# A change to a kernel

A Trainium2 kernel in Tile for eight cores. Each change is traced through the code before it is run; then its result is given, and at the end why.

## The inputs

From the reference program:

~~~python
kernel_name = 'mk_xattn_ffn_d1_seqx_r8_ecbbb5'
~~~

The reference program's inputs, by name, type and shape, before any split over the cores:

~~~text
x: bfloat16 [64, 128, 128]
ctx_768: bfloat16 [64, 77, 96]
L0_xattn_Wq: bfloat16 [128, 1024]
L0_xattn_Wk: bfloat16 [96, 1024]
L0_xattn_Wv: bfloat16 [96, 1024]
L0_xattn_Wo: bfloat16 [1024, 128]
L0_xattn_bo: bfloat16 [128]
L0_ffn_w_gate: bfloat16 [512, 128]
L0_ffn_w_up: bfloat16 [512, 128]
L0_ffn_w_down: bfloat16 [128, 512]
~~~

## The kernel

This version passes the check below.

~~~python
import concourse.bass as bass
import concourse.replica_groups as rg
from concourse import mybir
from concourse.masks import make_identity
BF = mybir.dt.bfloat16
F16 = mybir.dt.float16
F32 = mybir.dt.float32
I32 = mybir.dt.int32
ALU = mybir.AluOpType
ACTF = mybir.ActivationFunctionType
AX = mybir.AxisListType
ET = mybir.EngineType
ALL = ("core_a", "core_b", "hbm")
G = 4
NK = 77
LIMIT = 1e25
RND = 1536.0
def input_shard_spec():
    return {"x": (ALL, None, None), "ctx_768": (ALL, None, None)}
def peer(arm, logical):
    node = arm.node_id_4
    dst = rg.logical_to_physical_core_id(logical % 128, node)
    a = rg.CoreAddress.from_physical(dst)
    return a.pnc, a.rid, rg.get_dma_mask_from_physical(arm.pa.phys, dst)
def arrivals(arm):
    base, node = arm.logical - arm.logical % 8, arm.node_id_4
    me = rg.logical_to_physical_core_id(base % 128, node)
    return sum(
        rg.get_dma_mask_from_physical(rg.logical_to_physical_core_id((base + r) % 128, node), me).bit_count()
        for r in range(1, 8)
    )
def kernel(tc, ins, outs):
    nc = tc.nc
    out = outs[0]
    V, A, P, T, S = nc.vector, nc.scalar, nc.gpsimd, nc.tensor, nc.sync
    from contextlib import ExitStack
    with ExitStack() as es:
        cst = es.enter_context(tc.sbuf_pool(name="cst", bufs=1))
        wk = es.enter_context(tc.sbuf_pool(name="wk", bufs=3))
        ps = es.enter_context(tc.psum_pool(name="ps", bufs=2))
        recv = [cst.tile([128, 7, 256], BF, name=f"recv{g}") for g in range(G)]
        x_sb = cst.tile([128, G, 2, 128], BF, name="x_sb")
        ctx_sb = cst.tile([128, 5, 96], BF, name="ctx_sb")
        wq_sb = cst.tile([128, 1024], BF, name="wq_sb")
        wk_sb = cst.tile([128, 1024], BF, name="wk_sb")
        wv_sb = cst.tile([128, 1024], BF, name="wv_sb")
        wo_sb = cst.tile([128, 8, 128], BF, name="wo_sb")
        bo_sb = cst.tile([128, 128], BF, name="bo_sb")
        wf_sb = cst.tile([128, 3, 512], BF, name="wf_sb")
        x_v = ins["x"].rearrange("(g b) t d -> g (b t) d", g=G).rearrange("g (p j) d -> p g j d", j=2)
        c_v = ins["ctx_768"].rearrange("b k c -> (b k) c")
        S.dma_start(out=x_sb[:, 0:1], in_=x_v[:, 0:1])
        A.dma_start(out=ctx_sb[:, 0:4], in_=c_v[0:512].rearrange("(c p) d -> p c d", p=128))
        A.dma_start(out=ctx_sb[0:104, 4], in_=c_v[512:616])
        S.dma_start(out=wk_sb[0:96], in_=ins["L0_xattn_Wk"][:, :])
        S.dma_start(out=x_sb[:, 1:G], in_=x_v[:, 1:G])
        S.dma_start(out=wq_sb[:], in_=ins["L0_xattn_Wq"][:, :])
        A.dma_start(out=wv_sb[0:96], in_=ins["L0_xattn_Wv"][:, :])
        S.dma_start(out=wo_sb[:], in_=ins["L0_xattn_Wo"].rearrange("(c p) o -> p c o", p=128))
        S.dma_start(out=bo_sb[:], in_=ins["L0_xattn_bo"].rearrange("(o d) -> o d", o=1).to_broadcast([128, 128]))
        S.dma_start(out=wf_sb[:, 0], in_=ins["L0_ffn_w_gate"].rearrange("(p c) d -> p (c d)", c=4))
        S.dma_start(out=wf_sb[:, 1], in_=ins["L0_ffn_w_up"].rearrange("(p c) d -> p (c d)", c=4))
        S.dma_start(out=wf_sb[:, 2], in_=ins["L0_ffn_w_down"][:, :])
        idb = cst.tile([128, 128], BF, name="idb")
        make_identity(nc, idb[:])
        idh = cst.tile([128, 128], F16, name="idh")
        one0 = cst.tile([128, 128], BF, name="one0")
        V.memset(one0[:], 1.0)
        onef = cst.tile([128, 128], F32, name="onef")
        P.memset(onef[:], 1.0)
        avg = cst.tile([128, 128], BF, name="avg")
        V.memset(avg[:], 1.0 / 128)
        mhalf = cst.tile([128, G, 2], F32, name="mhalf")
        V.memset(mhalf[:], -0.5)
        wake = cst.tile([128, 1], F32, name="wake")
        A.activation(wake[:], one0[:, 0:1], ACTF.Exp)
        xnT = cst.tile([128, G, 256], BF, name="xnT")
        ctxT = cst.tile([128, 616], BF, name="ctxT")
        V.memset(wk_sb[96:128], 0.0)
        V.memset(wv_sb[96:128], 0.0)
        V.memset(ctxT[96:128], 0.0)
        QT = cst.tile([128, G, 8, 256], BF, name="QT")
        KT = cst.tile([128, G, 8, 154], BF, name="KT")
        VV = cst.tile([128, 8, 16, 66], BF, name="VV")
        V.memset(VV[64:128, 0:2], 0.0)
        ptb = [cst.tile([128, 2, 4, 128], BF, name=f"ptb{i}") for i in range(3)]
        V.memset(ptb[0][64:128], 0.0)
        P.memset(ptb[1][64:128], 0.0)
        P.memset(ptb[2][64:128], 0.0)
        P.memset(VV[64:128, 2], 0.0)
        P.memset(VV[0:NK, 0:3, :, 64:65], 1.0)
        P.tensor_copy(idh[:], idb[:])
        den = cst.tile([128, 8, 2, 2, 4], F32, name="den")
        x1 = cst.tile([128, G, 2, 128], F32, name="x1")
        wgu = cst.tile([128, 2, 512], BF, name="wgu")
        wd = cst.tile([128, 4, 128], BF, name="wd")
        xo = cst.tile([128, G, 256], BF, name="xo")
        ot = cst.tile([128, G, 8, 2, 2, 64], BF, name="ot")
        mv1 = cst.tile([128, G, 2, 2], F32, name="mv1")
        rs1 = cst.tile([128, G, 2], F32, name="rs1")
        nb1 = cst.tile([128, G, 2], F32, name="nb1")
        def evac(eng, dst, src):
            if eng is A:
                A.copy(dst, src)
            else:
                V.tensor_copy(dst, src)
        def stats(dst, src, nm):
            st = wk.tile([128, 2, 6], F32, name=f"st_{nm}", tag="st")
            for j in range(2):
                V.bn_stats(st[:, j], src[:, j])
            for j in range(2):
                V.bn_aggr(dst[:, j], st[:, j])
        st1 = cst.tile([128, G, 2, 6], F32, name="st1")
        def ln1_stats(g):
            for j in range(2):
                V.bn_stats(st1[:, g, j], x_sb[:, g, j])
            for j in range(2):
                V.bn_aggr(mv1[:, g, j], st1[:, g, j])
        def ln1_rstd(gs):
            V.tensor_scalar(rs1[:, gs], mv1[:, gs, :, 1], 1e-5, None, ALU.add)
            P.tensor_tensor(rs1[:, gs], rs1[:, gs], mhalf[:, gs], ALU.pow)
        def ln1_shift(gs):
            V.scalar_tensor_tensor(nb1[:, gs], mv1[:, gs, :, 0], -1.0, rs1[:, gs], ALU.mult, ALU.mult)
        xns = {}
        def ln1_apply(g, eng):
            xn = wk.tile([128, 2, 128], BF, name=f"xn{g}", tag="xn")
            for j in range(2):
                if eng is V:
                    V.tensor_scalar(xn[:, j], x_sb[:, g, j], mv1[:, g, j, 0:1], rs1[:, g, j:j + 1], ALU.subtract, ALU.mult)
                    continue
                eng.tensor_scalar(xn[:, j], x_sb[:, g, j], rs1[:, g, j:j + 1], nb1[:, g, j:j + 1], ALU.mult, ALU.add)
            xns[g] = xn
        def ln1_t(g):
            xn = xns.pop(g)
            pt = ps.tile([128, 2, 128], BF, name=f"xt{g}", tag="sm", bufs=3)
            for j in range(2):
                T.transpose(pt[:, j], xn[:, j], idb[:])
            V.tensor_copy(xnT[:, g], pt[:].rearrange("p j t -> p (j t)"))
        def ctx_t():
            pt = ps.tile([96, 616], BF, name="ctxT_ps", tag="sm", bufs=3)
            for c in range(5):
                n = 128 if c < 4 else 104
                T.transpose(pt[:, c * 128:c * 128 + n], ctx_sb[0:n, c], idb[0:n, 0:n])
            A.copy(ctxT[0:96], pt[:])
        def qt(g, c, eng):
            pq = ps.tile([128, 2, 256], F32, name=f"q{g}{c}", tag="sm", bufs=3)
            for i in range(2):
                T.matmul(pq[:, i], wq_sb[:, bass.ts(2 * c + i, 128)], xnT[:, g], start=True, stop=True)
            evac(eng, QT[:, g, 2 * c:2 * c + 2], pq[:])
        def kt(g, c, eng):
            n = 3 if c < 2 else 2
            pk = ps.tile([128, 3, 154], F32, name=f"k{g}{c}", tag="sm", bufs=3)
            for i in range(n):
                T.matmul(pk[:, i], wk_sb[:, bass.ts(3 * c + i, 128)], ctxT[:, g * 154:(g + 1) * 154], start=True, stop=True)
            evac(eng, KT[:, g, 3 * c:3 * c + n], pk[:, 0:n])
        def vv(b, i, eng):
            pv = ps.tile([NK, 512], F32, name=f"v{b}{i}", tag="sm", bufs=3)
            T.matmul(pv[:], ctxT[:, b * NK:(b + 1) * NK], wv_sb[:, bass.ts(i, 512)], start=True, stop=True)
            evac(eng, VV[0:NK, b, 8 * i:8 * i + 8, 0:64], pv[:].rearrange("k (h d) -> k h d", d=64))
        pts, ons, pTs = {}, {}, {}
        sps, oks = {}, {}
        def scores(n):
            b, c = divmod(n, 2)
            g, hb = divmod(b, 2)
            sp = [ps.tile([NK, 4, 128], F32, name=f"s{n}{s}", tag="s", bufs=3) for s in range(2)]
            for i in range(4):
                for s in range(2):
                    pr = 4 * c + i
                    rows = slice(64 * s, 64 * s + 64)
                    T.matmul(
                        sp[s][:, i].rearrange("k (j p) -> k j p", j=2),
                        KT[rows, g, pr, hb * NK:(hb + 1) * NK],
                        QT[rows, g, pr].rearrange("d (j h p) -> d j h p", j=2, h=2)[:, :, hb],
                        start=True, stop=True,
                    )
            sps[n] = sp
        def expo(n, s):
            A.activation(ptb[n % 3][0:NK, s], sps[n][s][:], ACTF.Exp, scale=0.125)
        def heads_mm(n, s):
            b, c = divmod(n, 2)
            pt = ptb[n % 3]
            o = ps.tile([128, 4, 65], F32, name=f"o{n}{s}", tag="o", bufs=2)
            for i in range(4):
                T.matmul(o[:, i], pt[:, s, i], VV[:, b, 2 * (4 * c + i) + s, 0:65], start=True, stop=True)
            V.reciprocal(den[:, b, c, s], o[:, :, 64])
            oks[n, s] = o
        def heads_norm(n, s, eng=V):
            b, c = divmod(n, 2)
            o = oks.pop((n, s))
            if c == 0 and s == 0:
                ons[b] = wk.tile([128, 2, 4, 2, 64], BF, name=f"on{b}", tag="on")
            if eng is A:
                for i in range(4):
                    A.mul(ons[b][:, c, i, s], o[:, i, 0:64], den[:, b, c, s, i:i + 1])
            else:
                eng.tensor_tensor(
                    ons[b][:, c, :, s], o[:, :, 0:64],
                    den[:, b, c, s].unsqueeze(2).to_broadcast([128, 4, 64]), ALU.mult,
                )
            if c == 1 and s == 1 and b < 7:
                g, hb = divmod(b, 2)
                ob = ons.pop(b)
                for j in range(2):
                    S.dma_start_transpose(
                        out=ot[:, g, :, j, hb],
                        in_=ob[64 * j:64 * j + 64].rearrange("p c i s d -> p (c i s d)"),
                    )
        def last_t(c):
            pt = ps.tile([128, 4, 128], BF, name=f"ot_ps{c}", tag="sm", bufs=3)
            for i in range(4):
                T.transpose(pt[:, i], ons[7][:, c, i].rearrange("p s d -> p (s d)"), idb[:])
            A.copy(ot[:, 3, 4 * c:4 * c + 4, :, 1], pt[:].rearrange("p i (j t) -> p i j t", j=2))
        xb = cst.tile([128, 2, 2, 128], F32, name="xb")
        def bias(g):
            for j in range(2):
                P.tensor_tensor(xb[:, g, j], x_sb[:, g, j], bo_sb[:], ALU.add)
        ys = {}
        def wo_mm(g, j):
            if j == 0:
                ys[g] = ps.tile([128, 2, 128], F32, name=f"y{g}", tag="sm", bufs=3)
            if g >= 2:
                T.matmul(ys[g][:, j], idb[:], x_sb[:, g, j], start=True, stop=False)
                T.matmul(ys[g][:, j], avg[:], bo_sb[:], start=False, stop=False)
            for pr in range(8):
                T.matmul(ys[g][:, j], ot[:, g, pr, j].rearrange("p h t -> p (h t)"), wo_sb[:, pr], start=pr == 0 and g < 2, stop=pr == 7)
        def wo_add(g):
            if g < 2:
                V.tensor_tensor(x1[:, g], ys[g][:], xb[:, g], ALU.add)
            else:
                A.copy(x1[:, g], ys[g][:])
        asum = cst.tile([128, 3], F32, name="asum")
        wm = cst.tile([128, 4], F32, name="wm")
        wr = cst.tile([128, 3], F32, name="wr")
        wc = cst.tile([128, 4], F32, name="wc")
        t1s = []
        wa = cst.tile([128, 3, 512], BF, name="wa")
        sgn = cst.tile([128, 2], BF, name="sgn")
        P.memset(sgn[:, 0:1], 2.0)
        P.memset(sgn[:, 1:2], -1.0)
        def ternary_abs(w):
            P.tensor_scalar(wa[:, w], wf_sb[:, w], 0.0, None, ALU.max)
        def ternary_sum():
            msum = ps.tile([128, 3], F32, name="wsum", tag="sm", bufs=3)
            for w in range(3):
                for c in range(4):
                    T.matmul(msum[:, w:w + 1], wa[:, w, bass.ts(c, 128)], sgn[:, 0:1], start=c == 0, stop=False)
                    T.matmul(msum[:, w:w + 1], wf_sb[:, w, bass.ts(c, 128)], sgn[:, 1:2], start=False, stop=c == 3)
            V.tensor_copy(asum[:], msum[:])
        def ternary_mean():
            msum = ps.tile([128, 3], F32, name="msum", tag="sm", bufs=3)
            T.matmul(msum[:], onef[:], asum[:], start=True, stop=True)
            V.tensor_scalar(wm[:, 0:3], msum[:], 1.0 / 65536, 1e-5, ALU.mult, ALU.max)
        def ternary_mean2():
            V.reciprocal(wr[:], wm[:, 0:3])
            P.tensor_tensor(wm[:, 3:4], wm[:, 1:2], wm[:, 2:3], ALU.mult)
            P.tensor_scalar(wc[:, 0:4], wm[:, 0:4], 1.0 / 127, 0.0, ALU.mult, ALU.add)
            P.tensor_scalar(wc[:, 1:2], wr[:, 1:2], 1e-5, 0.0, ALU.mult, ALU.add)
        def ternary_scaled():
            for w in range(3):
                t1 = wk.tile([128, 512], F16, name=f"t1{w}", tag="t1")
                P.tensor_scalar(t1[:], wf_sb[:, w], wr[:, w:w + 1], RND, ALU.mult, ALU.add)
                t1s.append(t1)
        def ternary_clip(w):
            V.tensor_scalar(t1s[w][:], t1s[w][:], RND + 1.0, RND - 1.0, ALU.min, ALU.max)
        def ternary_b(w):
            t1 = t1s[w]
            pw = ps.tile([128, 4, 128], F16, name=f"pw{w}", tag="sm", bufs=3)
            for c in range(4):
                src = t1[:, bass.ts(c, 128)] if w < 2 else t1[:].rearrange("o (p c) -> o c p", c=4)[:, c]
                T.transpose(pw[:, c], src, idh[:])
            dst = wgu[:, w] if w < 2 else wd[:].rearrange("p c o -> p (c o)")
            A.activation(dst, pw[:].rearrange("p c o -> p (c o)"), ACTF.Copy, bias=-RND)
        mv2 = cst.tile([128, G, 2, 2], F32, name="mv2")
        st2 = cst.tile([128, G, 2, 6], F32, name="st2")
        rs2 = cst.tile([128, G, 2], F32, name="rs2")
        c2 = cst.tile([128, G, 2, 128], F32, name="c2")
        am2 = cst.tile([128, G, 2], F32, name="am2")
        ri2 = cst.tile([128, G, 2], F32, name="ri2")
        f2 = cst.tile([128, G, 2], F32, name="f2")
        dq2 = cst.tile([128, G, 3, 2], F32, name="dq2")
        q2 = cst.tile([128, 8, 128], F16, name="q2")
        qT2 = cst.tile([128, 8, 128], BF, name="qT2")
        sg2 = cst.tile([128, 3, 512], F32, name="sg2")
        h2 = cst.tile([128, 3, 512], F32, name="h2")
        ah2 = cst.tile([128, 8], F32, name="ah2")
        th2 = cst.tile([128, 8], F32, name="th2")
        fh2 = cst.tile([128, 8], F32, name="fh2")
        dh2 = cst.tile([128, 8], F32, name="dh2")
        hq2 = cst.tile([128, 3, 512], F16, name="hq2")
        def ln2_stats(g):
            def stat():
                for j in range(2):
                    V.bn_stats(st2[:, g, j], x1[:, g, j])
            def aggr():
                for j in range(2):
                    V.bn_aggr(mv2[:, g, j], st2[:, g, j])
            def centre():
                for j in range(2):
                    if g < 3:
                        P.tensor_scalar(c2[:, g, j], x1[:, g, j], -1.0, mv2[:, g, j, 0:1], ALU.mult, ALU.add)
                    else:
                        A.activation(c2[:, g, j], x1[:, g, j], ACTF.Identity, scale=-1.0, bias=mv2[:, g, j, 0:1])
            return [stat, aggr, centre]
        def ln2_scales(g0, g1):
            gs, n = slice(g0, g1), g1 - g0
            def eps():
                V.tensor_scalar(rs2[:, gs], mv2[:, gs, :, 1], 1e-5, None, ALU.add)
                P.tensor_tensor(rs2[:, gs], rs2[:, gs], mhalf[:, gs], ALU.pow)
            def amax():
                V.tensor_reduce(am2[:, gs], c2[:, gs], AX.X, ALU.max, apply_absolute_value=True)
            def scale():
                V.tensor_tensor(am2[:, gs], am2[:, gs], rs2[:, gs], ALU.mult)
            def floor():
                V.tensor_scalar(am2[:, gs], am2[:, gs], 1e-5, None, ALU.max)
            def recip():
                V.reciprocal(ri2[:, gs], am2[:, gs])
            def factor():
                V.scalar_tensor_tensor(f2[:, gs], ri2[:, gs], -127.0, rs2[:, gs], ALU.mult, ALU.mult)
            def dequant():
                for g in range(g0, g1):
                    P.tensor_tensor(
                        dq2[:, g, 0:2], am2[:, g].unsqueeze(1).to_broadcast([128, 2, 2]),
                        wc[:, 0:4:3].unsqueeze(2).to_broadcast([128, 2, 2]), ALU.mult,
                    )
                    P.tensor_tensor(dq2[:, g, 2], ri2[:, g], wc[:, 1:2].to_broadcast([128, 2]), ALU.mult)
            return [eps, amax, scale, floor, recip, factor, dequant]
        def ln2(g):
            st, sc = ln2_stats(g), ln2_scales(g, g + 1)
            return [*st, *sc]
        qTs, pus, sgs, hTs = {}, {}, {}, {}
        def quant_x(t):
            g, j = divmod(t, 2)
            P.tensor_scalar(q2[:, t], c2[:, g, j], f2[:, g, j:j + 1], RND, ALU.mult, ALU.add)
        def codes_t(t, eng=A):
            pq = ps.tile([128, 128], F16, name=f"pq{t}", tag="sm", bufs=3)
            T.transpose(pq[:], q2[:, t], idh[:])
            if eng is A:
                A.activation(qT2[:, t], pq[:], ACTF.Copy, bias=-RND)
            else:
                V.tensor_scalar(qT2[:, t], pq[:], -RND, None, ALU.add)
        def gate_up(t, again=False):
            g, j = divmod(t, 2)
            nm, tag, bufs = (f"{t}r", "sm", 3) if again else (f"{t}", "s", 3)
            pg = ps.tile([128, 512], F32, name=f"pg{nm}", tag=tag, bufs=bufs)
            T.matmul(pg[:], qT2[:, t], wgu[:, 0], start=True, stop=True)
            if t not in pus:
                pus[t] = ps.tile([128, 512], F32, name=f"pu{nm}", tag=tag, bufs=bufs)
            T.matmul(pus[t][:], qT2[:, t], wgu[:, 1], start=True, stop=True)
            A.activation(sg2[:, t % 3], pg[:], ACTF.Silu, scale=dq2[:, g, 0, j:j + 1])
        def hid_mul(t):
            V.tensor_tensor(h2[:, t % 3], sg2[:, t % 3], pus.pop(t)[:], ALU.mult)
        def hid_max(t):
            V.tensor_reduce(ah2[:, t:t + 1], h2[:, t % 3], AX.X, ALU.max, apply_absolute_value=True)
        def hid_floor(t):
            g, j = divmod(t, 2)
            th = th2[:, t:t + 1]
            V.tensor_scalar(th, ah2[:, t:t + 1], 1.0 / 127, dq2[:, g, 2, j:j + 1], ALU.mult, ALU.max)
        def hid_q(t, eng):
            g, j = divmod(t, 2)
            th, fh, dh, hq = th2[:, t:t + 1], fh2[:, t:t + 1], dh2[:, t:t + 1], hq2[:, t % 3]
            V.reciprocal(fh, th)
            eng.tensor_scalar(hq, h2[:, t % 3], fh, RND, ALU.mult, ALU.add)
            P.tensor_tensor(dh, th, dq2[:, g, 1, j:j + 1], ALU.mult)
        def hidden_t(t):
            hq = hq2[:, t % 3]
            ph = ps.tile([128, 4, 128], F16, name=f"ph{t}", tag="sm", bufs=3)
            for k in range(4):
                T.transpose(ph[:, k], hq[:, bass.ts(k, 128)], idh[:])
            hT = wk.tile([128, 4, 128], BF, name=f"hT{t}", tag="hT")
            if t < 7:
                A.activation(hT[:], ph[:], ACTF.Copy, bias=-RND)
            else:
                V.tensor_scalar(hT[:], ph[:], -RND, None, ALU.add)
            hTs[t] = [hT[:, k] for k in range(4)]
        pys = {}
        def down(t):
            hT = hTs.pop(t)
            py = ps.tile([128, 128], F32, name=f"py{t}", tag="o" if t < 7 else "s", bufs=2 if t < 7 else 3)
            for k in range(4):
                T.matmul(py[:], hT[k], wd[:, k], start=k == 0, stop=k == 3)
            pys[t] = py
        def result(t):
            g, j = divmod(t, 2)
            if t < 4:
                yo = wk.tile([128, 128], F32, name=f"yo{t}", tag="yo")
                A.mul(yo[:], pys.pop(t)[:], dh2[:, t:t + 1])
                P.tensor_tensor(xo[:, g, bass.ts(j, 128)], yo[:], x1[:, g, j], ALU.add)
            else:
                V.scalar_tensor_tensor(xo[:, g, bass.ts(j, 128)], pys.pop(t)[:], dh2[:, t:t + 1], x1[:, g, j], ALU.mult, ALU.add)
        gd = cst.tile([128, 4], F32, name="gd")
        gi = cst.tile([1, 1], I32, name="gi")
        def guard_part(i):
            part = den[:, 0:7] if i == 0 else den[:, 7:8]
            V.tensor_reduce(gd[:, i:i + 1], part, AX.XYZW, ALU.max)
            V.tensor_reduce(gd[:, 2 + i:3 + i], part, AX.XYZW, ALU.min)
        def guard_flags():
            V.tensor_scalar(gd[:, 0:2], gd[:, 0:2], LIMIT, None, ALU.is_le)
            V.tensor_scalar(gd[:, 2:4], gd[:, 2:4], 1.0 / LIMIT, None, ALU.is_ge)
        def guard_sum():
            pg = ps.tile([1, 1], F32, name="guard", tag="o", bufs=2)
            for i in range(4):
                T.matmul(pg[:], onef[:, 0:1], gd[:, i:i + 1], start=i == 0, stop=i == 3)
            return pg
        def guard_load():
            return nc.values_load(gi[:], engines=[ET.PE, ET.Activation, ET.DVE, ET.Pool, ET.SP], min_val=0, max_val=512)
        def safe_heads():
            with tc.For_i(0, G) as g:
                with tc.For_i(0, 8) as pr:
                    qz = wk.tile([128, 256], BF, name="qz", tag="qz")
                    V.tensor_copy(qz[:], QT[:, bass.ds(g, 1), bass.ds(pr, 1)].rearrange("d a b t -> d (a b t)"))
                    kz = wk.tile([128, 2, 154], BF, name="kz", tag="kz")
                    V.memset(kz[:], 0.0)
                    for s in range(2):
                        rows = slice(64 * s, 64 * s + 64)
                        V.tensor_copy(kz[rows, s], KT[rows, bass.ds(g, 1), bass.ds(pr, 1)].rearrange("d a b k -> d (a b k)"))
                    for j in range(2):
                        for hb in range(2):
                            nm = f"{j}{hb}"
                            pe = wk.tile([64, 2, NK], BF, name=f"gp{nm}", tag="gp")
                            mx = wk.tile([64, 3, 2], F32, name=f"gm{nm}", tag="gm")
                            for s in range(2):
                                sp = ps.tile([64, NK], F32, name=f"gs{nm}{s}", tag="sm", bufs=3)
                                T.matmul(sp[:], qz[:, 128 * j + 64 * hb:128 * j + 64 * hb + 64], kz[:, s, hb * NK:(hb + 1) * NK], start=True, stop=True)
                                V.tensor_reduce(mx[:, 0, s:s + 1], sp[:], AX.X, ALU.max)
                                V.tensor_scalar(mx[:, 0, s:s + 1], mx[:, 0, s:s + 1], -0.125, None, ALU.mult)
                                A.activation(pe[:, s], sp[:], ACTF.Exp, scale=0.125, bias=mx[:, 0, s:s + 1])
                            V.tensor_reduce(mx[:, 1], pe[:], AX.X, ALU.add)
                            V.reciprocal(mx[:, 2], mx[:, 1])
                            pq = ps.tile([NK, 2, 64], BF, name=f"gt{nm}", tag="sm", bufs=3)
                            for s in range(2):
                                T.transpose(pq[:, s], pe[:, s], idb[0:64, 0:64])
                            pt = wk.tile([NK, 2, 64], BF, name=f"gq{nm}", tag="gq")
                            V.tensor_copy(pt[:], pq[:])
                            o = ps.tile([64, 2, 64], F32, name=f"go{nm}", tag="o", bufs=2)
                            for s in range(2):
                                vh = VV[0:NK, bass.ds(2 * g + hb, 1), bass.ds(2 * pr + s, 1), 0:64].rearrange("k a b e -> k (a b e)")
                                T.matmul(o[:, s], pt[:, s], vh, start=True, stop=True)
                            on = wk.tile([64, 2, 64], BF, name=f"gn{nm}", tag="gn")
                            for s in range(2):
                                V.tensor_scalar(on[:, s], o[:, s], mx[:, 2, s:s + 1], None, ALU.mult)
                            po = ps.tile([128, 64], BF, name=f"gr{nm}", tag="sm", bufs=3)
                            T.transpose(po[:], on[:].rearrange("t s e -> t (s e)"), idb[0:64, 0:64])
                            V.tensor_copy(ot[:, bass.ds(g, 1), bass.ds(pr, 1), j, hb].rearrange("d a b t -> d (a b t)"), po[:])
        warm = ps.tile([128, 8, 128], BF, name="warm", tag="sm", bufs=3)
        for i in range(24):
            T.transpose(warm[:, i % 8], idb[:], idb[:])
        es.enter_context(tc.manual_schedule(engines={ET.PE, ET.Activation, ET.DVE, ET.Pool}))
        def spin(k, tag="o"):
            w = ps.tile([128, 128], BF, name="spin", tag=tag, bufs=2 if tag == "o" else 3)
            for _ in range(k):
                T.transpose(w[:], idb[:], idb[:])
        nop = lambda: None
        def pad(b0, b1):
            for b in range(b0, b1):
                P.memset(VV[64:128, b], 0.0)
            P.memset(VV[0:NK, b0:b1, :, 64:65], 1.0)
        ln1_stats(0)
        ln1_rstd(slice(0, 1))
        ln1_stats(1)
        ln1_rstd(slice(1, 2))
        ctx_t()
        spin(7)
        kt(0, 0, A)
        kt(0, 1, A)
        kt(0, 2, A)
        spin(3)
        ln1_apply(0, V)
        ln1_shift(slice(1, 2))
        ln1_apply(1, P)
        ln1_t(0)
        vv(0, 0, A)
        spin(3)
        ln1_stats(2)
        pad(3, 6)
        qt(0, 0, V)
        qt(0, 1, A)
        scores(0)
        qt(0, 2, V)
        expo(0, 0)
        qt(0, 3, A)
        expo(0, 1)
        ln1_stats(3)
        ln1_rstd(slice(2, G))
        vv(0, 1, V)
        ln1_shift(slice(2, G))
        ln1_apply(2, P)
        ln1_apply(3, P)
        pad(6, 8)
        bias(0)
        bias(1)
        for w in range(3):
            ternary_abs(w)
        units = [[] for n in range(16)]
        units[0] = [lambda: vv(1, 0, A), lambda: vv(1, 1, V)]
        for g in range(1, G):
            units[4 * g - 4] += [lambda g=g: (ln1_t(g), kt(g, 0, A))]
            units[4 * g - 3] += [lambda g=g: kt(g, 1, A), lambda g=g: qt(g, 0, V), lambda g=g: qt(g, 1, A)]
            units[4 * g - 2] += [lambda g=g: kt(g, 2, A), lambda g=g: qt(g, 2, V), lambda g=g: qt(g, 3, A)]
            units[4 * g - 1] += [lambda g=g: vv(2 * g, 0, A), lambda g=g: vv(2 * g, 1, V), nop]
            units[4 * g] += [lambda g=g: vv(2 * g + 1, 0, A), lambda g=g: vv(2 * g + 1, 1, V)]
        units[12] += [lambda: ternary_b(0)]
        units[13] += [nop, lambda: ternary_b(1), nop]
        units[14] += [nop, lambda: wo_mm(2, 0), lambda: wo_mm(2, 1)]
        units[15] += [nop, nop, nop]
        later = []
        def both(*fs):
            return lambda: [f() for f in fs]
        for g in range(2):
            stat, aggr, centre, eps, amax, scale, floor, recip, factor, dequant = ln2(g)
            quants = [lambda t=t: quant_x(t) for t in (2 * g, 2 * g + 1)]
            steps = [lambda g=g: wo_mm(g, 0), lambda g=g: wo_mm(g, 1), lambda g=g: wo_add(g)]
            if g == 0:
                steps += [ternary_sum, stat, ternary_mean, both(aggr, centre), eps, ternary_mean2, nop]
            else:
                steps += [stat, both(aggr, centre), eps, nop, nop]
            steps += [amax, scale, both(floor, ternary_scaled) if g == 0 else floor, recip, both(factor, dequant, *quants)]
            later += [(4 * g + 6, f) for f in steps]
            if g == 0:
                later += [(9, lambda w=w: ternary_clip(w)) for w in range(3)]
        def slot(n):
            if later and later[0][0] <= n:
                later.pop(0)[1]()
        for n in range(15):
            u = units[n]
            scores(n + 1)
            expo(n + 1, 0)
            u[0]()
            heads_mm(n, 0)
            slot(n)
            expo(n + 1, 1)
            u[1]()
            heads_norm(n, 0)
            slot(n)
            heads_mm(n, 1)
            slot(n)
            u[2]()
            heads_norm(n, 1)
            slot(n)
        while later:
            slot(15)
        A.activation(wake[:], wake[:], ACTF.Silu)
        heads_mm(15, 0)
        codes_t(0, V)
        codes_t(1, V)
        wo_add(2)
        heads_mm(15, 1)
        gate_up(0)
        heads_norm(15, 0)
        guard_part(1)
        heads_norm(15, 1)
        guard_part(0)
        guard_flags()
        last_t(0)
        last_t(1)
        gate_up(1)
        codes_t(2)
        codes_t(3)
        pg = guard_sum()
        for f in ln2_stats(2):
            f()
        scales2 = ln2_scales(2, 3)
        scales2[0]()
        hid_mul(0)
        V.tensor_copy(gi[:], pg[:])
        wo_mm(3, 0)
        wo_mm(3, 1)
        wo_add(3)
        hid_max(0)
        gate_up(2)
        hid_floor(0)
        scales2[1]()
        hid_q(0, P)
        hid_mul(1)
        ok = guard_load()
        with tc.If(ok < 512, preferred_fallthrough_block=False):
            safe_heads()
            for g in range(G):
                wo_mm(g, 0)
                wo_mm(g, 1)
                wo_add(g)
                for f in ln2(g) if g < 2 else ln2_stats(g) + scales2[0:2 * (3 - g)]:
                    f()
            for t in range(4):
                quant_x(t)
            for t in range(4):
                codes_t(t)
            for t in range(3):
                gate_up(t, True)
                if t < 2:
                    hid_mul(t)
                if t == 0:
                    hid_max(t)
                    hid_floor(t)
                    hid_q(t, P)
        o_v = out.rearrange("(r g b) t d -> g r (b t) d", r=8, g=G).rearrange("g r (p j) d -> g p r (j d)", j=2)
        gate_up(3)
        ternary_b(2)
        scales2[2]()
        hid_max(1)
        scales2[3]()
        hid_floor(1)
        scales2[4]()
        hid_q(1, P)
        scales2[5]()
        quant_x(4)
        scales2[6]()
        quant_x(5)
        hid_mul(2)
        hidden_t(0)
        spin(16)
        stats3, scales3 = ln2_stats(3), ln2_scales(3, 4)
        stats3[0]()
        late = [scales3[0], *scales3[1:6], lambda: quant_x(6), lambda: quant_x(7), scales3[6]]
        spots = {2: 2, 3: 7}
        def ffn_step(t):
            n = spots.get(t, 0)
            def step():
                nonlocal n
                if n > 0:
                    late.pop(0)()
                    n -= 1
            if t == 2:
                hid_max(2)
                stats3[1]()
                hidden_t(1)
                codes_t(4)
                stats3[2]()
            if t < 6:
                gate_up(t + 2)
            if 3 <= t < 8:
                hid_max(t)
            step()
            if 1 <= t < 7:
                hid_mul(t + 1)
            step()
            if t < 8:
                hid_floor(t)
            step()
            while t == 3 and n > 0:
                step()
            if t < 8:
                hid_q(t, V if t == 7 else P)
            if 3 <= t < 8:
                result(t - 3)
            if t == 7:
                down(5)
                result(5)
            while n > 0:
                step()
            if 3 <= t < 9:
                hidden_t(t - 1)
            if 2 <= t < 7:
                down(t - 2)
            if t in (3, 4):
                spin(5)
            if t in (5, 6):
                spin(6, "s")
            if t == 8:
                down(6)
            if t == 9:
                down(7)
                result(6)
                result(7)
            if t == 2:
                codes_t(5)
            if t == 3:
                codes_t(6)
                codes_t(7)
        with tc.collective(replica_groups=[list(range(8))], shared_outs=[r[:] for r in recv], sems=G) as cc:
            def send(g):
                for arm in tc.SwitchCoreId([ET.Pool, ET.SP]):
                    rank = arm.logical % 8
                    if rank == 0:
                        S.dma_start(out=o_v[g, :, 0], in_=xo[:, g])
                        cc.wait_entry_barrier(synchronizes=[recv[g][:]])
                        cc.wait_inc(cc.sems[g], arrivals(arm), acquire=[recv[g][:]])
                        S.dma_start(out=o_v[g, :, 1:8], in_=recv[g][:])
                    else:
                        pnc, rid, mask = peer(arm, arm.logical - rank)
                        cc.remote_dma(recv[g][:, rank - 1], xo[:, g], remote_sem=cc.sems[g],
                                      pid=pnc, routing_id=rid, dma_engine_mask=mask)
            for t in range(2, 10):
                ffn_step(t)
                if t >= 4 and t % 2 == 0:
                    send((t - 4) // 2)
            send(3)
~~~

## The check

Each version is built for the chip and then run in the instruction-level simulator with its race detector on. The run must end, and the outputs must be finite and agree with the reference within bounds. A version can fail by a data race, a semaphore race, a deadlock, NaN or inf, wrong values, a read of memory that it has not written, or a refusal by the build. The simulator fills memory that was never written with NaN and refuses most reads of bytes that still belong to an earlier tile. Tile gives a tile its slot at its first write; tiles of one tag take their slots in the order in which the code first writes them, while other ready work may be reordered; a deadlock over slots is found when the kernel is built. The race detector takes semaphore waits and drains, with what follows from them, as order. Queue order serves between TensorE's matmuls and transposes, except in the row-tile case below; on another engine it does not order a compute instruction's write after an earlier compute instruction's read, whatever the distance. It also counts as data races, when nothing orders them, two engines on one PSUM bank and 32-partition quadrant, reads included; two matmuls from different row tiles of one tiling mode into one bank and quadrant; and two Pool instructions in which different Q7 cores both read or both write the same 16 partitions, the cores being counted from each operand's start partition. A wait on an engine's compute instruction covers its earlier compute instructions. Most reads of SBUF or PSUM bytes last written under another tensor's name are refused, padding included.

## Change 1, to the kernel above

~~~diff
--- before.py
+++ after.py
@@ -210,24 +210,16 @@
             for i in range(4):
                 T.transpose(pt[:, i], ons[7][:, c, i].rearrange("p s d -> p (s d)"), idb[:])
             A.copy(ot[:, 3, 4 * c:4 * c + 4, :, 1], pt[:].rearrange("p i (j t) -> p i j t", j=2))
-        xb = cst.tile([128, 2, 2, 128], F32, name="xb")
-        def bias(g):
-            for j in range(2):
-                P.tensor_tensor(xb[:, g, j], x_sb[:, g, j], bo_sb[:], ALU.add)
         ys = {}
         def wo_mm(g, j):
             if j == 0:
                 ys[g] = ps.tile([128, 2, 128], F32, name=f"y{g}", tag="sm", bufs=3)
-            if g >= 2:
-                T.matmul(ys[g][:, j], idb[:], x_sb[:, g, j], start=True, stop=False)
-                T.matmul(ys[g][:, j], avg[:], bo_sb[:], start=False, stop=False)
+            T.matmul(ys[g][:, j], idb[:], x_sb[:, g, j], start=True, stop=False)
+            T.matmul(ys[g][:, j], avg[:], bo_sb[:], start=False, stop=False)
             for pr in range(8):
-                T.matmul(ys[g][:, j], ot[:, g, pr, j].rearrange("p h t -> p (h t)"), wo_sb[:, pr], start=pr == 0 and g < 2, stop=pr == 7)
+                T.matmul(ys[g][:, j], ot[:, g, pr, j].rearrange("p h t -> p (h t)"), wo_sb[:, pr], start=False, stop=pr == 7)
         def wo_add(g):
-            if g < 2:
-                V.tensor_tensor(x1[:, g], ys[g][:], xb[:, g], ALU.add)
-            else:
-                A.copy(x1[:, g], ys[g][:])
+            A.copy(x1[:, g], ys[g][:])
         asum = cst.tile([128, 3], F32, name="asum")
         wm = cst.tile([128, 4], F32, name="wm")
         wr = cst.tile([128, 3], F32, name="wr")
@@ -387,22 +379,21 @@
                 P.tensor_tensor(xo[:, g, bass.ts(j, 128)], yo[:], x1[:, g, j], ALU.add)
             else:
                 V.scalar_tensor_tensor(xo[:, g, bass.ts(j, 128)], pys.pop(t)[:], dh2[:, t:t + 1], x1[:, g, j], ALU.mult, ALU.add)
-        gd = cst.tile([128, 4], F32, name="gd")
+        gd = cst.tile([128, 2, 8, 16], BF, name="gd")
         gi = cst.tile([1, 1], I32, name="gi")
-        def guard_part(i):
-            part = den[:, 0:7] if i == 0 else den[:, 7:8]
-            V.tensor_reduce(gd[:, i:i + 1], part, AX.XYZW, ALU.max)
-            V.tensor_reduce(gd[:, 2 + i:3 + i], part, AX.XYZW, ALU.min)
-        def guard_flags():
-            V.tensor_scalar(gd[:, 0:2], gd[:, 0:2], LIMIT, None, ALU.is_le)
-            V.tensor_scalar(gd[:, 2:4], gd[:, 2:4], 1.0 / LIMIT, None, ALU.is_ge)
+        GOOD = 2 * 128 * 128
+        def guard_flags(eng, b0, b1):
+            part = den[:, b0:b1].rearrange("p b c s i -> p b (c s i)")
+            eng.tensor_scalar(gd[:, 0, b0:b1], part, LIMIT, None, ALU.is_le)
+            eng.tensor_scalar(gd[:, 1, b0:b1], part, 1.0 / LIMIT, None, ALU.is_ge)
         def guard_sum():
-            pg = ps.tile([1, 1], F32, name="guard", tag="o", bufs=2)
-            for i in range(4):
-                T.matmul(pg[:], onef[:, 0:1], gd[:, i:i + 1], start=i == 0, stop=i == 3)
+            pg = ps.tile([1, 16], F32, name="guard", tag="o", bufs=2)
+            for b in range(8):
+                for i in range(2):
+                    T.matmul(pg[:], one0[:, 0:1], gd[:, i, b], start=b + i == 0, stop=b + i == 8)
             return pg
         def guard_load():
-            return nc.values_load(gi[:], engines=[ET.PE, ET.Activation, ET.DVE, ET.Pool, ET.SP], min_val=0, max_val=512)
+            return nc.values_load(gi[:], engines=[ET.PE, ET.Activation, ET.DVE, ET.Pool, ET.SP], min_val=0, max_val=GOOD)
         def safe_heads():
             with tc.For_i(0, G) as g:
                 with tc.For_i(0, 8) as pr:
@@ -486,8 +477,6 @@
         ln1_apply(2, P)
         ln1_apply(3, P)
         pad(6, 8)
-        bias(0)
-        bias(1)
         for w in range(3):
             ternary_abs(w)
         units = [[] for n in range(16)]
@@ -498,8 +487,8 @@
             units[4 * g - 2] += [lambda g=g: kt(g, 2, A), lambda g=g: qt(g, 2, V), lambda g=g: qt(g, 3, A)]
             units[4 * g - 1] += [lambda g=g: vv(2 * g, 0, A), lambda g=g: vv(2 * g, 1, V), nop]
             units[4 * g] += [lambda g=g: vv(2 * g + 1, 0, A), lambda g=g: vv(2 * g + 1, 1, V)]
-        units[12] += [lambda: ternary_b(0)]
-        units[13] += [nop, lambda: ternary_b(1), nop]
+        units[12] += [lambda: (ternary_b(0), codes_t(0))]
+        units[13] += [nop, lambda: (ternary_b(1), codes_t(1)), nop]
         units[14] += [nop, lambda: wo_mm(2, 0), lambda: wo_mm(2, 1)]
         units[15] += [nop, nop, nop]
         later = []
@@ -540,16 +529,13 @@
             slot(15)
         A.activation(wake[:], wake[:], ACTF.Silu)
         heads_mm(15, 0)
-        codes_t(0, V)
-        codes_t(1, V)
+        guard_flags(P, 0, 7)
         wo_add(2)
         heads_mm(15, 1)
         gate_up(0)
         heads_norm(15, 0)
-        guard_part(1)
+        guard_flags(V, 7, 8)
         heads_norm(15, 1)
-        guard_part(0)
-        guard_flags()
         last_t(0)
         last_t(1)
         gate_up(1)
@@ -561,7 +547,7 @@
         scales2 = ln2_scales(2, 3)
         scales2[0]()
         hid_mul(0)
-        V.tensor_copy(gi[:], pg[:])
+        V.tensor_reduce(gi[:], pg[:], AX.X, ALU.add)
         wo_mm(3, 0)
         wo_mm(3, 1)
         wo_add(3)
@@ -572,7 +558,7 @@
         hid_q(0, P)
         hid_mul(1)
         ok = guard_load()
-        with tc.If(ok < 512, preferred_fallthrough_block=False):
+        with tc.If(ok < GOOD, preferred_fallthrough_block=False):
             safe_heads()
             for g in range(G):
                 wo_mm(g, 0)
~~~

### Trace

1. Hunks, in order.
 - `xb` and `bias` go. `wo_mm` opens every g's group with the `idb`/`x_sb` and `avg`/`bo_sb` matmuls. `wo_add` is always `A.copy`. PSUM tag "sm", tile `y{g}`.
 - `gd` becomes [128, 2, 8, 16] BF. `guard_flags(eng, b0, b1)` replaces `guard_part` and the old flags. `guard_sum` fills a [1, 16] tile of tag "o" with 16 matmuls. `GOOD` is 32768, used in `values_load` and `If`.
 - The `bias` calls go.
 - `units[12]` and `units[13]` gain `codes_t(0)` and `codes_t(1)` (tag "sm", ScalarE).
 - After the loop, the two VectorE `codes_t` calls go. `guard_flags(P, 0, 7)` and `guard_flags(V, 7, 8)` come in.
 - `gi` is written by `V.tensor_reduce(gi[:], pg[:], AX.X, ALU.add)`.
 - The `If` compares with `GOOD`.

2. `wo_mm` for g = 0, 1. For j = 0 the identity matmul has `start=True`, then avg, then eight with `start=False`, the last with `stop`. Does the start for j = 1 damage j = 0? Both halves share one 2 KiB bank. The Trainium skill states that first_mm clears bits over the whole bank and keeps the data. All ten matmuls of j = 0 precede the start of j = 1, so no later add lands on j = 0. The numbers: identity times bf16 x gives x; 128 rows of bo/128 add up to bo. 1/128 is exact in bf16. The residual plus bias matches the removed `xb`, which was also x + bo.

3. Operands of those matmuls at their first use, n = 6: `x_sb` comes from two SP DMAs, `bo_sb` from another, `avg` from `V.memset`, `idb` from `make_identity`. All are written before, under those names. No reader of `xb` is left: the old `wo_add` was the only one. The waits that vanish with `bias` were Pool's on x_sb and bo_sb and VectorE's on xb; the new PE reads carry their own from Tile.

4. `wo_add(0)` on ScalarE: item 3 of `later`, third slot of n = 6. The matmuls are items 1 and 2, traced earlier. `stat` on VectorE follows as item 5 and reads x1. "sm" has three slots; between y0's first write and its read, u[1] of n = 6, a single `qt`, allocates one tile. No tile is needed that waits on something traced later.

5. Does `codes_t(0)` read q2 before `quant_x(0)` writes it? Count `later`. g = 0 gives 3 + 7 + 5 = 15 items, then 3 clips, then g = 1 gives 3 + 5 + 5 = 13; 31 in all. Slots run four per n from 6: items 1–4 at n = 6, 5–8 at 7, 9–12 at 8, 13–16 at 9. Item 15, `both(factor, dequant, *quants)`, is in n = 9, which writes q2[:, 0] and q2[:, 1] on Pool. Clips end with item 18 in n = 10. The reads are in n = 12 and n = 13, three and four trips later.

6. Which unit holds them? `units[12]` has `vv(7, 0)` and `vv(7, 1)` from g = 3, so the new pair is u[2]. `units[13]` is nop, pair, nop. Each list has three entries. `codes_t(2)` and `codes_t(3)` stay after the loop; their `quant_x` calls are in item 31, n = 13.

7. Slots of "sm" in n = 12 to 14: v70, v71, pw0, pq0, then pw1, pq1, then y2. pq0 takes the slot of the tile three before it (v70), read by ScalarE in u[0]. pw1 follows v71, read by VectorE in u[1]. pq1 follows pw0, and y2 follows pq0; both were evacuated by ScalarE before. y2 stays held until `wo_add(2)` after the loop, and no "sm" tile is first written between. Then `last_t(0)`, `last_t(1)`, pq2 and pq3 rotate, each read by ScalarE at once. No slot cycle.

8. `codes_t` with the default engine: `A.activation(qT2[:, t], pq[:], ACTF.Copy, bias=-RND)`, the form already used for t = 2 and by `ternary_b`. Codes are integers of at most 127, exact in bf16. The Trainium skill puts copy in every table set, so the Exp set in force at n = 12 serves it. `gate_up(0)` reads qT2 later, and the safe path rewrites it.

9. Guard flags. den is [128, 8, 2, 2, 4]; merging c, s, i gives [128, 7, 16] for Pool and [128, 1, 16] for VectorE. Batches 0–6 are written by n = 13, all traced before the Pool call. Batch 7 is written by n = 14 and 15; `heads_mm(15, 1)` precedes the VectorE call, so every one of its 16 values exists. Both operands are in SBUF, hence legal for Pool as regards memory. Pool's two instructions start at partition 0 over all 128, so each Q7 core keeps its own partitions. The bytes of Pool's and VectorE's halves of gd are disjoint. A flag that compares false would send the kernel to the safe path.

10. `guard_sum`: start is b + i == 0, true only at (0, 0). Stop is b + i == 8, true only at (7, 1). Each matmul has [128, 1] of bf16 ones against gd[:, i, b], [128, 16] bf16. Each column reaches 8·2·128 = 2048; 16 columns give 32768 = 2·128·128. That equals `GOOD`, so the fast path holds when every flag is 1. All sums are exact in fp32. The "o" tile takes the slot of o(15, 0), released by `heads_norm(15, 0)`, traced before.

11. `gi` from the reduce: [1, 16] PSUM fp32 in, [1, 1] I32 in SBUF out, one PSUM input on VectorE. The Trainium skill says the engine computes in fp32, exact below 2^24, so 32768 converts exactly. Does the builder take an integer output of an adding reduce as low-precision accumulation? Other adding reduces here write F32, so no printed line settles it. The output has four bytes, but the check's exact test is not visible.

12. Space: xb frees 2048 bytes per partition; gd takes 512 where it took 16. PSUM tags and their bufs stay as they were.

13. Weighing. No order, slot or initialisation fault follows from the lines. The riskiest moved read is `codes_t(0)`, closed by item 15 of `later` falling in n = 9. The riskiest operand is the I32 output of the reduce, a possible build refusal that nothing printed confirms. The forecast is a pass, with that refusal as the main alternative.

Verdict before the run: it passes the check (chance of passing: 60 in 100).

### Result

The version was refused by the build.

~~~text
ValueError: Not accumulating in float32! This might be a precision bug. Fix or silence `with nc.allow_low_precision(reason=...):`
~~~

## Trying a fix

Steps 11 and 13 named this refusal. `V.tensor_reduce(gi[:], pg[:], AX.X, ALU.add)` is the only adding reduce whose output, `gi` in I32, is "not float32". The total of 32768 has to be accumulated in an F32 tile first, and only then converted to `gi`.

~~~diff
--- before.py
+++ after.py
@@ -382,4 +382,5 @@
         gd = cst.tile([128, 2, 8, 16], BF, name="gd")
         gi = cst.tile([1, 1], I32, name="gi")
+        gf = cst.tile([1, 1], F32, name="gf")
         GOOD = 2 * 128 * 128
         def guard_flags(eng, b0, b1):
@@ -548,5 +549,6 @@
         scales2[0]()
         hid_mul(0)
-        V.tensor_reduce(gi[:], pg[:], AX.X, ALU.add)
+        V.tensor_reduce(gf[:], pg[:], AX.X, ALU.add)
+        V.tensor_copy(gi[:], gf[:])
         wo_mm(3, 0)
         wo_mm(3, 1)
~~~

The reduce now writes F32, like the adding reduce into `mx`, and the copy converts 32768 exactly, as the old copy into `gi` converted its count. Tile orders the copy after the reduce. `gf` adds four bytes of data per partition before padding, less than `xb` freed. The refusal ended the build early, so a fault in the moved `codes_t` or the Pool flags could still show; none follows from the lines. Chance of passing: 84 in 100.

The patched version passed the check.

The run confirms that the F32 output of the reduce satisfies the build and that no second fault of the whole change shows in the check; the patched version was not run on a chip. The patch cures the fault for the check. It keeps all of change 1 and costs one more VectorE instruction and the small tile `gf`. The F32 tile was not the only way past the refusal, as the try has it: the message also offers `nc.allow_low_precision`, which would have left the I32 output as it was. No other printed adding `tensor_reduce` needs mending.

## Why change 1 failed

The rule comes from the message: an adding reduce is to accumulate in float32 unless `nc.allow_low_precision` covers it. Before the change, the sum over flags was finished in fp32 PSUM by the matmuls of `guard_sum`, and `V.tensor_copy(gi[:], pg[:])` only converted the finished total. A copy accumulates nothing, so its integer output was no matter for this check.

On a chip. The build refuses this version, so no program exists and nothing reaches a chip.

The trace in hindsight. Step 11 met the right line and asked the right question, "Does the builder take an integer output of an adding reduce as low-precision accumulation?", then left it open with "no printed line settles it". The I32 dtype of `gi` was printed, the check described to the reader allows for refusals by the build, and the trace itself noted that other adding reduces write F32; the kernel prints just one, into `mx`. That contrast was a warning, though no proof. The exact sums of steps 10 and 11 could not answer a check on dtype, which does not look at values.

Step 13 then named this operand the riskiest and the refusal the main alternative, and still forecast a pass. The recounts hold: 31 items in `later`, item 15 in n = 9, 32768 equal to `GOOD`. The trace reported no second fault, and the patched version's pass agrees.

To carry over. When a change brings in an adding `tensor_reduce`, check that its output is F32, with a separate copy where an integer is needed, or that `nc.allow_low_precision` covers it on purpose; exact integer sums alone do not satisfy a check on dtype.
